# Attention main loop: P·V split by key rows instead of query columns, PE issue order rearranged by row half, completion semaphores split to match

A Trainium2 kernel in raw Bass, reviewed for correctness before it was run.

## The reference

~~~python
import numpy as np
import jax
import jax.numpy as jnp
def _softmax(x, axis=-1):
    return jax.nn.softmax(x, axis=axis)
def _gelu(x):
    return jax.nn.gelu(x, approximate=True)
def _silu(x):
    return jax.nn.silu(x)
def _sigmoid(x):
    return jax.nn.sigmoid(x)
def _layernorm(x, axis=-1, eps=1e-05):
    m = jnp.mean(x, axis=axis, keepdims=True)
    v = jnp.var(x, axis=axis, keepdims=True)
    return (x - m) / jnp.sqrt(v + eps)
def _scatter_add(tgt, idx, src, axis=0):
    return tgt.at[idx].add(src)
def _segment_sum(src, seg, n):
    return jax.ops.segment_sum(src, seg, n)
kernel_name = 'mk_cond_resid_d2_seqx_r4_6558fc'
def setup_inputs(seed: int=0):
    np.random.seed(seed)
    _w = jnp.asarray
    def _rec_inputs():
        import jax
        import jax.numpy as jnp
        _rk = jax.random.key(seed)
        x = -0.0003929 + 0.9999 * jax.random.normal(jax.random.fold_in(_rk, 1), (2, 1024, 256), jnp.float32)
        _lenS = 1024 - jax.random.randint(jax.random.fold_in(_rk, 7), (2,), 0, max(1, 1024 // 4) + 1, jnp.int32)
        _lenS2 = 1024 - jax.random.randint(jax.random.fold_in(_rk, 8), (2,), 0, max(1, 1024 // 4) + 1, jnp.int32)
        cond_256 = -0.0209273 + 1.04763 * jax.random.normal(jax.random.fold_in(_rk, 11), (2, 64), jnp.float32)
        return (x, cond_256)
    x, cond_256 = _rec_inputs()
    def _L0_cond_setup():
        import jax, jax.numpy as jnp
        import numpy as np
        EPS = 1e-08
        def hamilton(q1, q2):
            w1, x1, y1, z1 = (q1[..., i, :] for i in range(4))
            w2, x2, y2, z2 = (q2[..., i, :] for i in range(4))
            w = w1 * w2 - x1 * x2 - y1 * y2 - z1 * z2
            x = w1 * x2 + x1 * w2 + y1 * z2 - z1 * y2
            y = w1 * y2 - x1 * z2 + y1 * w2 + z1 * x2
            z = w1 * z2 + x1 * y2 - y1 * x2 + z1 * w2
            return jnp.stack([w, x, y, z], axis=-2)
        def _normalize(q):
            return q / jnp.sqrt(jnp.sum(q * q, axis=0, keepdims=True) + EPS)
        key = jax.random.key(seed)
        k1, k2, k3, k4 = jax.random.split(key, 4)
        B, T, d_model = (4, 1024, 256)
        quat_dim = d_model // 4
        x = jax.random.normal(k1, (B, T, d_model), dtype=jnp.float32)
        q_left = jax.random.normal(k2, (4, quat_dim), dtype=jnp.float32)
        q_right = jax.random.normal(k3, (4, quat_dim), dtype=jnp.float32)
        spectral_gate = jax.random.uniform(k4, (1, 1, 1, quat_dim), dtype=jnp.float32)
        return {'x': x, 'q_left': q_left, 'q_right': q_right, 'spectral_gate': spectral_gate}
    _L0_cond_all = _L0_cond_setup()
    _L0_cond_in = {k: v for k, v in _L0_cond_all.items() if k in ('q_right', 'spectral_gate')}
    del _L0_cond_all
    def _L1_cond_setup():
        import jax, jax.numpy as jnp
        import numpy as np
        D_MODEL = 256
        D_T = 64
        N_HEADS = 16
        HIDDEN = 4 * D_MODEL
        EPS = 1e-06
        def _tc_rmsnorm(x, t, gw, gb, bw, bb):
            g = (t @ gw.T + gb)[:, None, :]
            b = (t @ bw.T + bb)[:, None, :]
            inv_rms = jax.lax.rsqrt(jnp.mean(x * x, axis=-1, keepdims=True) + EPS)
            return g * x * inv_rms + b
        def _attention(x, Wq, Wk, Wv, Wo):
            B, L, D = x.shape
            H = N_HEADS
            dh = D // H
            scale = np.sqrt(dh).astype(np.float32)
            q = (x @ Wq.T).reshape(B, L, H, dh)
            k = (x @ Wk.T).reshape(B, L, H, dh)
            v = (x @ Wv.T).reshape(B, L, H, dh)
            attn = jnp.einsum('blhd,bmhd->bhlm', q, k) / scale
            p = jax.nn.softmax(attn, axis=-1)
            o = jnp.einsum('bhlm,bmhd->blhd', p, v).reshape(B, L, D)
            return o @ Wo.T
        def _swiglu(x, gate_w, hid_w, out_w):
            return jax.nn.silu(x @ gate_w.T) * (x @ hid_w.T) @ out_w.T
        key = jax.random.key(seed)
        ks = jax.random.split(key, 20)
        B, L = (8, 256)
        s_d = 1.0 / np.sqrt(D_MODEL)
        s_t = 1.0 / np.sqrt(D_T)
        s_h = 1.0 / np.sqrt(HIDDEN)
        return {'x': jax.random.normal(ks[0], (B, L, D_MODEL), jnp.float32), 't': jax.random.normal(ks[1], (B, D_T), jnp.float32), 'Wq': jax.random.normal(ks[2], (D_MODEL, D_MODEL), jnp.float32) * s_d, 'Wk': jax.random.normal(ks[3], (D_MODEL, D_MODEL), jnp.float32) * s_d, 'Wv': jax.random.normal(ks[4], (D_MODEL, D_MODEL), jnp.float32) * s_d, 'Wo': jax.random.normal(ks[5], (D_MODEL, D_MODEL), jnp.float32) * s_d, 'g1w': jax.random.normal(ks[6], (D_MODEL, D_T), jnp.float32) * s_t, 'g1b': jnp.ones((D_MODEL,), jnp.float32), 'b1w': jax.random.normal(ks[7], (D_MODEL, D_T), jnp.float32) * s_t, 'b1b': jnp.zeros((D_MODEL,), jnp.float32), 'g2w': jax.random.normal(ks[8], (D_MODEL, D_T), jnp.float32) * s_t, 'g2b': jnp.ones((D_MODEL,), jnp.float32), 'b2w': jax.random.normal(ks[9], (D_MODEL, D_T), jnp.float32) * s_t, 'b2b': jnp.zeros((D_MODEL,), jnp.float32), 'gate_w': jax.random.normal(ks[10], (HIDDEN, D_MODEL), jnp.float32) * s_d, 'hid_w': jax.random.normal(ks[11], (HIDDEN, D_MODEL), jnp.float32) * s_d, 'out_w': jax.random.normal(ks[12], (D_MODEL, HIDDEN), jnp.float32) * s_h}
    _L1_cond_all = _L1_cond_setup()
    _L1_cond_in = {k: v for k, v in _L1_cond_all.items() if k in ('Wq', 'Wk', 'Wv', 'Wo', 'g1w', 'g1b', 'b1w', 'b1b', 'g2w', 'g2b', 'b2w', 'b2b', 'gate_w', 'hid_w', 'out_w')}
    del _L1_cond_all
    return {'x': x, 'cond_256': cond_256, 'L0_cond_q_right': _L0_cond_in['q_right'], 'L0_cond_spectral_gate': _L0_cond_in['spectral_gate'], 'L1_cond_Wq': _L1_cond_in['Wq'], 'L1_cond_Wk': _L1_cond_in['Wk'], 'L1_cond_Wv': _L1_cond_in['Wv'], 'L1_cond_Wo': _L1_cond_in['Wo'], 'L1_cond_g1w': _L1_cond_in['g1w'], 'L1_cond_g1b': _L1_cond_in['g1b'], 'L1_cond_b1w': _L1_cond_in['b1w'], 'L1_cond_b1b': _L1_cond_in['b1b'], 'L1_cond_g2w': _L1_cond_in['g2w'], 'L1_cond_g2b': _L1_cond_in['g2b'], 'L1_cond_b2w': _L1_cond_in['b2w'], 'L1_cond_b2b': _L1_cond_in['b2b'], 'L1_cond_gate_w': _L1_cond_in['gate_w'], 'L1_cond_hid_w': _L1_cond_in['hid_w'], 'L1_cond_out_w': _L1_cond_in['out_w']}
def reference(x, cond_256, L0_cond_q_right, L0_cond_spectral_gate, L1_cond_Wq, L1_cond_Wk, L1_cond_Wv, L1_cond_Wo, L1_cond_g1w, L1_cond_g1b, L1_cond_b1w, L1_cond_b1b, L1_cond_g2w, L1_cond_g2b, L1_cond_b2w, L1_cond_b2b, L1_cond_gate_w, L1_cond_hid_w, L1_cond_out_w):
    import jax
    import jax.numpy as jnp
    def _L0_cond_ref(x, q_left, q_right, spectral_gate):
        import jax, jax.numpy as jnp
        import numpy as np
        EPS = 1e-08
        def hamilton(q1, q2):
            w1, x1, y1, z1 = (q1[..., i, :] for i in range(4))
            w2, x2, y2, z2 = (q2[..., i, :] for i in range(4))
            w = w1 * w2 - x1 * x2 - y1 * y2 - z1 * z2
            x = w1 * x2 + x1 * w2 + y1 * z2 - z1 * y2
            y = w1 * y2 - x1 * z2 + y1 * w2 + z1 * x2
            z = w1 * z2 + x1 * y2 - y1 * x2 + z1 * w2
            return jnp.stack([w, x, y, z], axis=-2)
        def _normalize(q):
            return q / jnp.sqrt(jnp.sum(q * q, axis=0, keepdims=True) + EPS)
        B, T, d_model = x.shape
        quat_dim = d_model // 4
        x_quat = x.reshape(B, T, 4, quat_dim)
        x_spectral = jnp.fft.fft(x_quat, axis=1)
        x_filtered = jnp.fft.ifft(x_spectral * spectral_gate, axis=1).real.astype(x.dtype)
        q_left_n = _normalize(q_left)
        q_right_n = _normalize(q_right)
        conj_sign = jnp.array([1.0, -1.0, -1.0, -1.0], dtype=x.dtype)[:, None]
        q_right_conj = q_right_n * conj_sign
        x_right = hamilton(x_filtered, q_right_conj)
        x_rotated = hamilton(q_left_n, x_right)
        return x_rotated.reshape(B, T, d_model)
    def _L1_cond_ref(x, t, Wq, Wk, Wv, Wo, g1w, g1b, b1w, b1b, g2w, g2b, b2w, b2b, gate_w, hid_w, out_w):
        import jax, jax.numpy as jnp
        import numpy as np
        D_MODEL = 256
        D_T = 64
        N_HEADS = 16
        HIDDEN = 4 * D_MODEL
        EPS = 1e-06
        def _tc_rmsnorm(x, t, gw, gb, bw, bb):
            g = (t @ gw.T + gb)[:, None, :]
            b = (t @ bw.T + bb)[:, None, :]
            inv_rms = jax.lax.rsqrt(jnp.mean(x * x, axis=-1, keepdims=True) + EPS)
            return g * x * inv_rms + b
        def _attention(x, Wq, Wk, Wv, Wo):
            B, L, D = x.shape
            H = N_HEADS
            dh = D // H
            scale = np.sqrt(dh).astype(np.float32)
            q = (x @ Wq.T).reshape(B, L, H, dh)
            k = (x @ Wk.T).reshape(B, L, H, dh)
            v = (x @ Wv.T).reshape(B, L, H, dh)
            attn = jnp.einsum('blhd,bmhd->bhlm', q, k) / scale
            p = jax.nn.softmax(attn, axis=-1)
            o = jnp.einsum('bhlm,bmhd->blhd', p, v).reshape(B, L, D)
            return o @ Wo.T
        def _swiglu(x, gate_w, hid_w, out_w):
            return jax.nn.silu(x @ gate_w.T) * (x @ hid_w.T) @ out_w.T
        x = x + _attention(_tc_rmsnorm(x, t, g1w, g1b, b1w, b1b), Wq, Wk, Wv, Wo)
        return x + _swiglu(_tc_rmsnorm(x, t, g2w, g2b, b2w, b2b), gate_w, hid_w, out_w)
    x = x + _L0_cond_ref(x, cond_256, L0_cond_q_right, L0_cond_spectral_gate)
    x = x + _L1_cond_ref(x, cond_256, L1_cond_Wq, L1_cond_Wk, L1_cond_Wv, L1_cond_Wo, L1_cond_g1w, L1_cond_g1b, L1_cond_b1w, L1_cond_b1b, L1_cond_g2w, L1_cond_g2b, L1_cond_b2w, L1_cond_b2b, L1_cond_gate_w, L1_cond_hid_w, L1_cond_out_w)
    return x
_drawn_inputs = setup_inputs
def setup_inputs(seed=0):
    import zlib
    import numpy as np
    out = dict(_drawn_inputs(seed))
    spreads = {'L1_cond_g1b': (1.0, 0.2),
     'L1_cond_b1b': (0.0, 0.1),
     'L1_cond_g2b': (1.0, 0.2),
     'L1_cond_b2b': (0.0, 0.1)}
    factors = {}
    for name, (base, spread) in spreads.items():
        noise = np.random.default_rng([zlib.crc32(name.encode()), seed]).standard_normal(out[name].shape)
        drawn = base * np.exp(spread * noise) if base else spread * noise
        out[name] = jnp.asarray(drawn.astype(out[name].dtype))
    for name, factor in factors.items():
        out[name] = (out[name] * factor).astype(out[name].dtype)
    return out
~~~

## The kernel before

This version passed the check below.

Parts that the change does not touch are left out, as marked.

~~~python
import concourse.bass as bass
from concourse import mybir
from contextlib import ExitStack
P = 128
BATCH, SEQ, D = 2, 1024, 256
HEADS, DH = 16, 16
HIDDEN = 1024
QUAT = D // 4
DT = 64
TOK = BATCH * SEQ
NT = TOK // P
CT = 4
CW = CT * P
NCH = NT // CT
BCH = NCH // BATCH
KT = D // P
GH = 4
NG = BATCH * HEADS // GH
LT = SEQ // P
HALF = 512
NHALF = SEQ // HALF
QT = HALF // P
VW = DH + 1
Q_PARTS = (0, 0, 1)
K_PARTS = (0, 1, 0)
PROD_ROWS = DH * len(K_PARTS)
ALL_ROWS = PROD_ROWS + 2
ROWS = 64
PAIRS = GH // 2
SLOTS = 3
EB = 3
PR = 8
LEAD = 12
HT = HIDDEN // P
DVE_CHUNKS = 3
DVE_NORMS = 2
DIRECT = 2
COEFS = 39
QEPS, NEPS = 1e-8, 1e-6
def build(nc, xt, cond, coef, wt, gwt, ft, out):
    f32, f32r, bf16 = mybir.dt.float32, mybir.dt.float32r, mybir.dt.bfloat16
    ALU, ACT, AX = mybir.AluOpType, mybir.ActivationFunctionType, mybir.AxisListType
    ctx = ExitStack()
    with ctx:
        def sb(name, shape, dt, scope=None):
            return (scope or ctx).enter_context(nc.sbuf_tensor(name, shape, dt))
        def sem(name):
            return ctx.enter_context(nc.semaphore(name))
# ... lines 49 to 88 left out
        prob = [sb(f"prob{i}", [P, HALF], f32, scope_b) for i in range(PR)]
        ot = sb("ot", [P, HALF], f32, scope_b)
        f_raw = sb("f_raw", [P, 2, 512], f32, scope_b)
        fw_hi = sb("fw_hi", [P, 2, KT, HIDDEN], f32r, scope_b)
# ... lines 93 to 108 left out
        psum = ctx.enter_context(nc.psum_tensor("psum", [P, 8, 512], f32))
        scr_qk = nc.dram_tensor("scr_qk", (2, 2, D, TOK), f32, kind="Internal").ap()
        scr_max = nc.dram_tensor("scr_max", (NG * NHALF, 2, GH * QT, P), f32, kind="Internal").ap()
        plan, bank_total = {}, [0] * 8
        before = {}
        def plan_tile(key, bank):
            before[key] = bank_total[bank]
            bank_total[bank] += 1
            plan[key] = (len(plan), bank, bank_total[bank])
        def qkv(c):
            return [("QK", c, j) for j in range(4)] + [("V", c, pair) for pair in range(2)]
        NSTEP = NG * NHALF * LT
        UNITS = NG * GH * LT
        GU = GH * LT
        HU = GH * QT
        T_AT = 2
        first_items = ([("max", u) for u in range(HU + T_AT)] + [("T", 0)]
                       + [("max", u) for u in range(HU + T_AT, HU + LEAD)])
        def unit(u):
            half, pair, t, e = u % GU // HU, u % HU // (2 * QT), u % (2 * QT) // 2, u % 2
            return u // GU, e, pair, half * QT + t
        def head_rows(e, n):
            return slice(ROWS * e, ROWS * e + n)
        HEAD_ORDER = ((0, 0), (0, 1), (1, 0), (1, 1))
        half_done = NSTEP // BATCH
        placed = {half_done + d: item for d, item in (
            (-4, ("a_T", 0, 0)), (-3, ("a_T", 0, 1)), (-1, ("WO", 0, 0)), (2, ("WO", 0, 1)),
            (5, ("a_T", 1, 0)), (7, ("a_T", 1, 1)), (10, ("WO", 1, 0)), (13, ("WO", 1, 1)),
            (15, ("y_T", 0, 0)), (18, ("y_T", 0, 1)), (23, ("y_T", 1, 0)), (26, ("y_T", 1, 1)))}
# ... lines 138 to 143 left out
        def max_items(step):
            first = HU + LEAD + 2 * step
            return [("max", first), ("max", first + 1)] if first < UNITS else []
        def side_items(step):
            items = []
            if step % LT == 1 and step > LT:
                items.append(("O", step // LT - 1))
            if step in placed:
                items.append(placed[step])
            first = HU + LEAD + 2 * step
            if first % HU == T_AT and first // HU - 1 < NG * NHALF:
                items.append(("T", first // HU - 1))
            return items
        last_output = ("O", NG * NHALF - 1)
        max_no = {}
        for item in [i for i in first_items if i[0] == "max"] + [i for step in range(NSTEP) for i in max_items(step)]:
            max_no[item] = len(max_no)
        e_no = {("S", 0, 0): 0, ("S", 0, 1): 1}
        for step in range(NSTEP):
            for item in ([("S", step, 2), ("S", step, 3)] + side_items(step)
                         + [("S", step + 1, i) for i in range(2) if step + 1 < NSTEP]):
                e_no[item] = len(e_no)
        maxima_first = 2
        early = [("W", 0), ("L0", 0), ("SC", 0), ("L0", 1), ("xs_T", 0), ("SC", 1), ("W", 1), ("L0", 2),
                 ("QK", 0, 0), ("QK", 0, 1), ("xs_T", 1), ("SC", 2)]
        early += [("SEL", w, pair, 0) for pair in range(PAIRS) for w in (1, 0)]
        early += [("V", 0, 0), ("QK", 1, 0), ("QK", 1, 1), ("V", 0, 1)]
        early += [("SEL", w, pair, 1) for pair in range(PAIRS) for w in (1, 0)]
        tail = [("L0", 3), ("SC", 3), ("QK", 0, 2), ("QK", 0, 3), ("xs_T", 2), ("V", 1, 0), ("V", 1, 1),
                ("QK", 1, 2), ("QK", 1, 3)] + qkv(2) + [("xs_T", 3)] + qkv(3)
        pending = list(first_items)
        prep = early + [("switch",)] + [("item", it) for it in pending[:maxima_first]]
        pending = pending[maxima_first:]
        for i, what in enumerate(tail):
            prep.append(what)
            take = -(-len(pending) // (len(tail) - i))
            prep += [("item", it) for it in pending[:take]]
            pending = pending[take:]
        def direct(c, j):
            return c < BCH and j < DIRECT
        qk_tiles = [step[1:] for step in prep if step[0] == "QK"]
        qk_no = {tile: i for i, tile in enumerate(qk_tiles)}
        rest_no = {tile: i for i, tile in enumerate(tile for tile in qk_tiles if not direct(*tile))}
        def part_buffer(c, j):
            return 4 + j if j < DIRECT and c % 2 else j
        ring, width = [0], [8]
        def plan_ring(key):
# ... lines 191 to 209 left out
        OUT_LAG = 2
# ... lines 211 to 216 left out
        for step in fin:
            if step[0] == "F":
                n = step[1]
                if n < len(ffn_units):
                    plan_ring(("gate", n))
                    plan_ring(("hid", n))
                if n >= OUT_LAG and ffn_units[n - OUT_LAG][1] == HT - 1:
                    for tt in range(CT):
                        plan_tile(("out", ffn_units[n - OUT_LAG][0], tt), tt)
# ... lines 226 to 248 left out
        xn_hi_ready = sem("xn_hi_ready")
        xn_lo_ready = sem("xn_lo_ready")
        part1_ready = sem("part1_ready")
        rest_ready = sem("rest_ready")
        parts_ready = sem("parts_ready")
        parts_saved = [sem(f"parts_saved{i}") for i in range(4 + DIRECT)]
        stack_loaded = [sem(f"stack_loaded{i}") for i in range(SLOTS)]
        max_loaded = [sem(f"max_loaded{i}") for i in range(NHALF * SLOTS)]
        nmax_saved = sem("nmax_saved")
        max_filled = sem("max_filled")
        max_used = sem("max_used")
        ones_loaded = sem("ones_loaded")
        o_cleared = sem("o_cleared")
        scores_filled = sem("scores_filled")
        e_used = sem("e_used")
        pv_done = sem("pv_done")
        o_copied = sem("o_copied")
        nmax_hi_ready = sem("nmax_hi_ready")
        nmax_split = sem("nmax_split")
        rsum_ready = sem("rsum_ready")
        o_normed = sem("o_normed")
        wo_added = sem("wo_added")
        at_hi_ready = sem("at_hi_ready")
        squares_done = sem("squares_done")
        x12_ready = sem("x12_ready")
# ... lines 274 to 295 left out
        def max_slot(item):
            s = 2 * (max_no[item] % 2)
            return psum[:, s:s + 2, :]
        def e_bank(*item):
            return psum[:, 4 + e_no[item] % EB, :]
        O_BANK = psum[:, 7, :]
        def gb_col(b, norm, off, kt):
# ... lines 303 to 310 left out
        def wait_item(eng, *item):
            eng.wait_ge(max_used, max_no[item] + 1)
        def wait_e_used(eng, *item):
            if item in (("T", 0), last_output):
                wait_evacuated(eng, *item)
            else:
                eng.wait_ge(e_used, e_no[item] + 1)
        def last_o_of(c):
            return NHALF * (NG // BATCH * (c // BCH + 1) - 1) + c % BCH
        def fw_dst(n, part):
            r, i = n // 2, n % 2
            if r < 4:
# ... lines 323 to 325 left out
        def wait_cut(eng, *item):
            eng.wait_ge(cut_ready, cut_no[item] + 1)
        def cut_dst(item, part):
            hi_lo = (at_hi, at_lo) if item[0] == "a_T" else (yn_hi[item[1]], yn_lo[item[1]])
            return hi_lo[part][:, item[2], :]
        def wait_saved(eng, j, c):
            count = c // 2 + 1 if j < DIRECT else c + 1
            eng.wait_ge(parts_saved[part_buffer(c, j)], 16 * count)
        def wait_preparation(eng):
            wait_filled(eng, *last_use[NCH - 1][1])
            eng.wait_ge(parts_ready, len(rest_no))
            for j in range(4):
                wait_saved(eng, j, NCH - 1)
# ... lines 339 to 341 left out
        def _(sp):
            sp.dma_start(qc[:, :], coef).then_inc(coef_loaded, 16)
            def load_x(c):
                sp.dma_start(x_t[c % 2][:, :, :], xt[c].rearrange("p (k t) -> p k t", k=KT)).then_inc(x_loaded[c], 16)
            load_x(1)
            sp.dma_start(gw[:, :, :], gwt).then_inc(cond_loaded, 16)
            sp.dma_start(cond_bc[:, :, :], cond.partition_broadcast(P)).then_inc(cond_loaded, 16)
            def copy_ones():
                for pair in range(PAIRS):
                    for c in range(BCH):
                        wait_evacuated(sp, "SEL", 1, pair, c)
                for i in range(1, SLOTS):
                    for e in range(2):
                        rows = slice(ROWS * e + PROD_ROWS, ROWS * e + ALL_ROWS)
                        sp.dma_start(k_st[i][rows, :, :].bitcast(f32), k_st[0][rows, :, :].bitcast(f32)
                                     ).then_inc(ones_loaded, 16)
            def save_parts(c, j):
                if direct(c, j):
                    wait_evacuated(sp, "QK", c, j)
                else:
                    sp.wait_ge(parts_ready, rest_no[c, j] + 1)
                ch = (j // 2) * P
                sp.dma_start(scr_qk[j % 2, :, ch:ch + P, c * CW:(c + 1) * CW].rearrange("a p t -> p a t"),
                             qk_parts[part_buffer(c, j)][:, :, :].bitcast(f32)
                             ).then_inc(parts_saved[part_buffer(c, j)], 16)
            def load_stack(g):
                b, hg = g // (NG // BATCH), g % (NG // BATCH)
                if g >= SLOTS:
                    sp.wait_ge(pv_done, (g - SLOTS + 1) * NHALF * LT)
                for j in (hg // 2 * 2, hg // 2 * 2 + 1):
                    for c in range(BCH):
                        wait_saved(sp, j, b * BCH + c)
                ch, tok = slice(hg * GH * DH, (hg + 1) * GH * DH), slice(b * SEQ, (b + 1) * SEQ)
                for w, (stack, parts) in enumerate(((q_st, Q_PARTS), (k_st, K_PARTS))):
                    for i, part in enumerate(parts):
                        src = scr_qk[w, part, ch, tok].rearrange("(p e d) t -> e d p t", e=2, d=DH)
                        for e in range(2):
                            row = ROWS * e + DH * i
                            sp.dma_start(stack[g % SLOTS][row:row + DH, :, :].bitcast(f32), src[e]
                                         ).then_inc(stack_loaded[g % SLOTS], 16)
            def load_max(n):
                slot, half = n // NHALF % SLOTS, n % NHALF
                sp.wait_ge(nmax_split, n + 1)
                sp.dma_start(scr_max[n].rearrange("a r l -> r a l"), nmax_t[:, :, :].bitcast(f32)).then_inc(nmax_saved, 16)
                sp.wait_ge(nmax_saved, 16 * (n + 1))
                src = scr_max[n].rearrange("a (e p t) l -> e a p (t l)", e=2, p=PAIRS)
                for e in range(2):
                    sp.dma_start(q_st[slot][ROWS * e + PROD_ROWS:ROWS * e + ALL_ROWS, :, half * HALF:(half + 1) * HALF
                                            ].bitcast(f32), src[e]
                                 ).then_inc(max_loaded[NHALF * slot + half], 16)
            for step in prep:
                what, rest = step[0], step[1:]
                if what == "L0" and rest[0] + 2 < NCH:
                    wait_filled(sp, "L0", rest[0], 1)
                    load_x(rest[0] + 2)
                elif what == "QK":
# ... lines 398 to 400 left out
                    elif rest == (1, 3):
                        load_stack(2)
                elif step == ("item", ("max", 1)):
                    copy_ones()
                elif step == ("item", ("T", 0)):
                    load_max(0)
            for g in range(1, NG):
                if SLOTS <= g + 1 < NG:
                    load_stack(g + 1)
                load_max(NHALF * g - 1)
                load_max(NHALF * g)
            load_max(NHALF * NG - 1)
            def store(c, first, last):
                for tt in range(first, last):
                    wait_evacuated(sp, "out", c, tt)
                rows = slice((c % BCH) * CW + first * P, (c % BCH) * CW + last * P)
                sp.dma_start(out[c // BCH, rows, :].rearrange("(t p) d -> p t d", p=P),
# ... lines 418 to 420 left out
            for tt in range(CT):
                store(NCH - 1, tt, tt + 1)
            sp.wait_ge(stored, 16 * (NCH - 1 + CT))
        @block.gpsimd
        def _(pool):
# ... lines 426 to 434 left out
            nc.gpsimd.tensor_tensor(small[:, 10:12], small[:, 6:8], neg_half[:, 0:2], ALU.pow).then_inc(norms_rooted, 1)
            nc.gpsimd.memset(v_sb[:, :, :, DH:VW], 1.0).then_inc(consts_ready, 1)
            def low_weights(i):
                pool.wait_ge(w_hi_ready, i + 1)
# ... lines 439 to 553 left out
        def _(act):
# ... lines 555 to 568 left out
            def norm_affine(norm, c, kt):
# ... lines 570 to 572 left out
                if norm and c == BCH:
                    act.wait_ge(cut_ready, len(cuts))
                elif norm:
                    act.wait_ge(yn_lo_ready, KT * (c - BCH - 1) + kt + 1)
# ... lines 577 to 582 left out
            def part1(c, j):
                n = rest_no.get((c, j))
                wait_filled(act, "QK", c, j)
                if c >= (2 if j < DIRECT else 1):
                    wait_saved(act, j, c - (2 if j < DIRECT else 1))
                scale = 1.0 if j % 2 else DH ** -0.5
                nc.scalar.activation(qk_parts[part_buffer(c, j)][:, 0, :], bank_of("QK", c, j), ACT.Copy, scale=scale
# ... lines 590 to 599 left out
            for step in prep:
# ... lines 601 to 636 left out
                elif what == "V":
# ... lines 638 to 641 left out
                    wait_filled(act, "V", c, pair)
                    nc.scalar.activation(v_sb[:, t:t + 2, :, 0:DH],
                                         bank_of("V", c, pair).rearrange("p (t h d) -> p t h d", t=2, d=DH),
                                         ACT.Copy).then_inc(free_sem("V", c, pair), 1)
                elif step == ("item", ("T", 0)):
                    wait_filled(act, "T", 0)
                    copy_maxima(0, bank_of("T", 0)).then_inc(free_sem("T", 0), 1)
            def copy_outputs(n, src):
                if n:
                    act.wait_ge(o_normed, n)
                o = src.rearrange("p (t h d) -> p t h d", t=CT, h=GH)
                return nc.scalar.activation(o_raw[:, :, :, :], o[:, :, :, 0:VW], ACT.Copy)
            def side_item(item):
                act.wait_ge(scores_filled, e_no[item] + 1)
                src = e_bank(*item)
                if item[0] == "T":
                    ins = copy_maxima(item[1], src)
                elif item[0] == "O":
                    ins = copy_outputs(item[1], src)
                elif item[0] == "WO":
                    t = item[1] * CT + 2 * item[2]
                    ins = nc.scalar.activation(attn[:, t:t + 2, :], src.rearrange("p (t d) -> p t d", t=2), ACT.Copy)
                else:
                    i = cut_no[item]
                    if i >= 2:
                        wait_cut(act, *cuts[i - 2])
                    if item[0] == "y_T":
                        ins = nc.scalar.activation(yn_f[:, i % 2, :], src, ACT.Identity,
                                                   scale=gb_col(item[1] // BCH, 1, 0, item[2]),
                                                   bias=gb_col(item[1] // BCH, 1, 1, item[2]))
                    else:
                        ins = nc.scalar.activation(yn_f[:, i % 2, :], src, ACT.Copy)
                ins.then_inc(e_used, 1)
            wait_preparation(act)
            for s in range(NSTEP + 1):
                if s < NSTEP:
                    for h in range(GH):
                        act.wait_ge(scores_filled, e_no["S", s, h] + 1)
                        if s >= PR // GH and h == 0:
                            act.wait_ge(pv_done, s - PR // GH + 1)
                        nc.scalar.activation(prob[(GH * s + h) % PR][:, :], e_bank("S", s, h), ACT.Exp
                                             ).then_inc(e_used, 1)
                if s and s % LT == 0:
                    o = s // LT - 1
                    act.wait_ge(pv_done, s)
                    if o:
                        act.wait_ge(scores_filled, e_no["O", o - 1] + 1)
                    nc.scalar.activation(ot[:, :], O_BANK, ACT.Copy).then_inc(o_copied, 1)
                for item in side_items(s) if s < NSTEP else []:
                    side_item(item)
                if s in square_steps:
                    c, pair = square_steps[s]
                    act.wait_ge(wo_added, 2 * c + pair + 1)
                    for i in range(2):
                        sum_squares(1, c * CT + 2 * pair + i, attn[:, c * CT + 2 * pair + i, :])
                if s in fw_loads:
# ... lines 698 to 706 left out
            for step in fin:
# ... lines 708 to 722 left out
                elif what == "F":
                    n = rest[0]
                    if n < len(ffn_units):
                        wait_filled(act, "gate", n)
                        if n >= 2:
# ... lines 728 to 733 left out
        def _(dve):
# ... lines 735 to 744 left out
            for pair in range(PAIRS):
                heads = ident[:, 2 * DH * pair:2 * DH * (pair + 1)].rearrange("p (e d) -> p e d", e=2).unsqueeze(2)
                for w, parts in enumerate((Q_PARTS, K_PARTS)):
                    for part in range(2):
# ... lines 749 to 751 left out
                        nc.vector.tensor_copy(dst[:, :, at[0]:at[-1] + 1:step, :],
                                              heads.to_broadcast([P, 2, len(at), DH])).then_inc(sel_ready, 1)
            dve.wait_ge(coef_loaded, 16)
            link(nc.vector.tensor_tensor(small[:, 0:6], qc[:, 0:6], qc[:, 0:6], ALU.mult))
# ... lines 756 to 790 left out
            def mean_squares(norm, c):
                t = slice(c * CT, (c + 1) * CT)
                nc.vector.tensor_scalar(ms[:, norm, t], sumsq[:, norm, t], 1.0 / D, NEPS, ALU.mult, ALU.add
                                        ).then_inc(ms_ready, 1)
            def scale_tokens(norm, c, src, dst, ready):
                dve.wait_ge(inv_ready, NCH * norm + c + 1)
                for i in range(CT):
                    n = c * CT + i
                    last = nc.vector.tensor_scalar(dst[:, i, :], src[:, n, :], inv_rms[:, norm, n:n + 1], None,
                                                   ALU.mult)
                last.then_inc(ready, 1)
            def item_of_max_slot(item):
                what, n = item[0], item[1]
                slot = max_slot(item)
                dve.wait_ge(max_filled, max_no[item] + 1)
                if what == "max":
                    b, (_, e, pair, t) = n // HU % 2, unit(n)
                    t %= QT
                    nc.vector.tensor_reduce(out=nmax[:, b, e, pair, t:t + 1], in_=slot, axis=AX.XY, op=ALU.max,
                                            negate=True).then_inc(max_used, 1)
            def reciprocal_sums(n):
                wait_e_used(dve, "O", n)
                if n:
                    dve.wait_ge(o_normed, n)
                nc.vector.reciprocal(rsum[:, :, :, :], o_raw[:, :, :, DH:VW]).then_inc(rsum_ready, 1)
            for step in prep:
                what, rest = step[0], step[1:]
# ... lines 818 to 824 left out
                elif what == "SC":
# ... lines 826 to 828 left out
                    if c < DVE_CHUNKS:
# ... lines 830 to 833 left out
                        scale_tokens(0, c, x1, xs[c % 2], xs_ready)
                elif what == "xs_T" and rest[0] < DVE_NORMS:
                    c = rest[0]
                    for kt in range(KT):
# ... lines 838 to 858 left out
            if prep_total[7]:
                dve.wait_ge(evacuated[7], prep_total[7])
            nc.vector.memset(O_BANK, 0.0).then_inc(o_cleared, 1)
            wait_preparation(dve)
            for s in range(NSTEP):
# ... lines 864 to 914 left out
        def _(pe):
            def blocks(dst, srcs):
                for i, src in enumerate(srcs):
                    last = nc.tensor.transpose(dst[:, i * P:(i + 1) * P], src, ident[:, :])
                return last
            def transposes(key, srcs):
# ... lines 921 to 926 left out
            def project_out(dst, pair):
                for i in range(2):
                    t = slice((2 * pair + i) * P, (2 * pair + i + 1) * P)
                    last = split_product(dst[:, i * D:(i + 1) * D],
                                         [(at_hi[:, kt, t], at_lo[:, kt, t]) for kt in range(KT)],
                                         [(wo_hi[:, kt, :], wo_lo[:, kt, :]) for kt in range(KT)])
                return last
            def split_product(dst, stationary, moving, first=True, last=True):
                passes = [(s, m) for (sh, sl), (mh, ml) in zip(stationary, moving)
                          for s, m in ((sl, mh), (sh, ml), (sh, mh))]
                for i, (s, m) in enumerate(passes):
                    ins = nc.tensor.matmul(dst, s, m, start=first and i == 0, stop=last and i == len(passes) - 1)
                return ins
            pe.wait_ge(consts_ready, 1)
# ... lines 941 to 944 left out
            def operands_loaded(g):
                loads = g // SLOTS + (1 if g % SLOTS else 0)
                if loads:
                    pe.wait_ge(stack_loaded[g % SLOTS], 16 * 4 * len(K_PARTS) * loads)
            def scores_to_max(item, half):
                g, e, pair, lt = unit(item[1])
                rows = head_rows(e, PROD_ROWS)
                return nc.tensor.matmul(max_slot(item)[:, half, :], q_st[g % SLOTS][rows, pair, lt * P:(lt + 1) * P],
                                        k_st[g % SLOTS][rows, pair, half * 512:(half + 1) * 512],
                                        start=True, stop=True)
            def max_around(item, step, heads):
                pe.wait_ge(max_used, max_no[item] - 1)
                if item[1] % GU == 0:
                    operands_loaded(item[1] // GU)
                scores_to_max(item, 0)
                for i in heads:
                    scores(step, i)
                scores_to_max(item, 1).then_inc(max_filled, 1)
            def do_item(item):
                n = item[1]
                if max_no[item] >= 2:
                    pe.wait_ge(max_used, max_no[item] - 1)
                else:
                    for i in range(4):
                        pe.wait_ge(evacuated[i], before_items[i])
                if n % GU == 0:
                    operands_loaded(n // GU)
                if n < GU and n % (2 * QT) == 0:
                    half, pair = n // HU, n % HU // (2 * QT)
                    for c in range(BCH):
                        wait_evacuated(pe, "SEL", 1, pair, c)
                    wait_evacuated(pe, "SEL", 0, pair, half)
                scores_to_max(item, 0)
                last = scores_to_max(item, 1)
                last.then_inc(max_filled, 1)
            def transpose_maxima(n, dst):
                wait_item(pe, "max", HU * n + HU - 1)
                return nc.tensor.transpose(dst[0:HU, 0:P], nmax[:, n % 2, :, :, :].rearrange("p e a t -> p (e a t)"),
                                           ident[:, :])
            def transpose_outputs(n, dst):
                pe.wait_ge(o_copied, n + 1)
                return blocks(dst, [ot[:, t * P:(t + 1) * P] for t in range(CT)])
            def attn_blocks(c, kt):
                pe.wait_ge(o_normed, last_o_of(c) + 1)
                return a_blocks(c, kt)
            def do_side(item):
                what, n = item[0], item[1]
                pe.wait_ge(e_used, e_no[item] - EB + 1)
                dst = e_bank(*item)
                if what == "T":
                    last = transpose_maxima(n, dst)
                elif what == "O":
                    last = transpose_outputs(n, dst)
                elif what == "a_T":
                    last = blocks(dst, attn_blocks(n, item[2]))
                elif what == "WO":
                    wait_cut(pe, "a_T", n, 1)
                    last = project_out(dst, item[2])
                else:
                    pe.wait_ge(ys_ready, n + 1)
                    last = blocks(dst, y_blocks(item[2]))
                last.then_inc(scores_filled, 1)
            def scores(s, i):
                g, half, kt = s // (NHALF * LT), s // LT % NHALF, s % LT
                n = e_no["S", s, i]
                e, pair = HEAD_ORDER[i]
                rows = head_rows(e, ALL_ROWS)
                if n >= EB:
                    pe.wait_ge(e_used, n - EB + 1)
                if s % LT == 0 and i == 0:
                    pe.wait_ge(max_loaded[NHALF * (g % SLOTS) + half], 16 * 2 * (g // SLOTS + 1))
                nc.tensor.matmul(e_bank("S", s, i), k_st[g % SLOTS][rows, pair, kt * P:(kt + 1) * P],
                                 q_st[g % SLOTS][rows, pair, half * HALF:(half + 1) * HALF],
                                 start=True, stop=True).then_inc(scores_filled, 1)
            def values(s, part):
                g, kt = s // (NHALF * LT), s % LT
                b, hg = g // (NG // BATCH), g % (NG // BATCH)
                cols = slice(part * (HALF // 2), (part + 1) * (HALF // 2))
                pe.wait_ge(e_used, e_no["S", s, 3] + 1)
                if kt == 0 and part == 0:
                    if s:
                        pe.wait_ge(o_copied, s // LT)
                    else:
                        pe.wait_ge(o_cleared, 1)
                for i, (e, pair) in enumerate(HEAD_ORDER):
                    h = 2 * pair + e
                    last = nc.tensor.matmul(O_BANK[32 * h:32 * h + VW, cols], v_sb[:, b * LT + kt, hg * GH + h, :],
                                            prob[(GH * s + i) % PR][:, cols], start=kt == 0 and part == 0,
                                            stop=kt == LT - 1, skip_group_check=True)
                if part == 1:
                    last.then_inc(pv_done, 1)
            for step in prep:
                what, rest = step[0], step[1:]
                if what == "L0":
                    c = rest[0]
                    if c == 0:
                        pe.wait_ge(rot_ready, 1)
                    pe.wait_ge(x_loaded[c], 16)
                    for pair in range(2):
                        wait_bank(pe, "L0", c, pair)
                        for i in range(2):
                            t = 2 * pair + i
                            for kt in range(KT):
                                last = nc.tensor.matmul(bank_of("L0", c, pair)[:, i * D:(i + 1) * D],
                                                        x_t[c % 2][:, kt, t * P:(t + 1) * P], rot[:, kt, :],
                                                        start=kt == 0, stop=kt == KT - 1)
# ... lines 1051 to 1056 left out
                elif what == "QK":
# ... lines 1058 to 1061 left out
                    hi, lo = xn_hi[c % 2], xn_lo[c % 2]
                    cols = slice((j // 2) * P, (j // 2 + 1) * P)
                    wait_bank(pe, "QK", c, j)
                    split_product(bank_of("QK", c, j),
                                  [(w_hi[:, j % 2, kt, cols], w_lo[:, j % 2, kt, cols]) for kt in range(KT)],
                                  [(hi[:, kt, :], lo[:, kt, :]) for kt in range(KT)]).then_inc(tile_filled, 1)
                elif what == "V":
# ... lines 1069 to 1072 left out
                    for i in range(2):
                        t = slice((2 * pair + i) * P, (2 * pair + i + 1) * P)
                        last = split_product(bank_of("V", c, pair)[:, i * D:(i + 1) * D],
                                             [(hi[:, kt, t], lo[:, kt, t]) for kt in range(KT)],
                                             [(w_hi[:, 2, kt, :], w_lo[:, 2, kt, :]) for kt in range(KT)])
                    last.then_inc(tile_filled, 1)
                elif what == "SEL":
                    w, pair, c = rest
                    pe.wait_ge(sel_ready, 1 + 4 * PAIRS)
                    wait_evacuated(pe, "QK", c, w)
                    wait_bank(pe, *step)
                    parts = qk_parts[part_buffer(c, w)]
                    nc.tensor.matmul(bank_of(*step), sel[:, pair, w, 0, :], parts[:, 0, :], start=True, stop=False)
                    nc.tensor.matmul(bank_of(*step), sel[:, pair, w, 1, :], parts[:, 1, :], start=False, stop=True
                                     ).then_inc(tile_filled, 1)
                elif step == ("item", ("T", 0)):
                    wait_bank(pe, "T", 0)
                    transpose_maxima(0, bank_of("T", 0)).then_inc(tile_filled, 1)
                elif what == "item":
                    do_item(rest[0])
            for i in range(4, 8):
                pe.wait_ge(evacuated[i], prep_total[i])
            pe.wait_ge(ones_loaded, 16 * 2 * (SLOTS - 1))
            pe.wait_ge(w_lo_ready, 4)
            for s in range(NSTEP + 1):
                items = max_items(s) if s < NSTEP else []
                pair = len(items) >= 2 and items[0][0] == items[-1][0] == "max"
                if s == 0:
                    for i in range(2):
                        scores(s, i)
                if s >= 1:
                    values(s - 1, 0)
                if s < NSTEP:
                    if pair:
                        max_around(items[0], s, (2, 3))
                    else:
                        for i in (2, 3):
                            scores(s, i)
                for item in side_items(s) if s < NSTEP else []:
                    do_side(item)
                if s >= 1:
                    values(s - 1, 1)
                if s + 1 < NSTEP:
                    if pair:
                        max_around(items[-1], s + 1, (0, 1))
                    else:
                        for i in (0, 1):
                            scores(s + 1, i)
                elif pair:
                    do_item(items[-1])
            pe.wait_ge(e_used, len(e_no))
            for step in fin:
                what, rest = step[0], step[1:]
                if what == "a_T":
                    transposes(("a_T", *rest), attn_blocks(*rest))
                    continue
                if what == "WO":
                    c, pair = rest
                    for kt in range(KT):
# ... lines 1132 to 1146 left out
                if n == OUT_LAG:
                    pe.wait_ge(max_used, len(max_no))
                if n < len(ffn_units):
                    c, ht = ffn_units[n]
                    if n == 0:
                        pe.wait_ge(cut_ready, len(cuts))
                        pe.wait_ge(fw_ready, len(fw_steps))
                    if ht == 0 and c >= BCH:
                        pe.wait_ge(yn_lo_ready, KT * (c - BCH + 1))
                    cols = slice(ht * P, (ht + 1) * P)
                    for w, name in enumerate(("gate", "hid")):
                        wait_bank(pe, name, n)
# ... lines 1159 to 1198 left out
def kernel(**inputs):
# ... lines 1200 to 1211 left out
    for name, value in laid.items():
        arrays[f"in_{name}"] = _np.ascontiguousarray(value)
        args.append(nc.dram_tensor(f"in_{name}", value.shape, _mybir.dt.from_np(value.dtype), kind="ExternalInput").ap())
    args.append(nc.dram_tensor("out_x", (BATCH, SEQ, D), _mybir.dt.float32, kind="ExternalOutput").ap())
# ... lines 1216 to 1219 left out
~~~

## The change

Scores and row-maximum products already use only half of the PE rows, because each head's operands sit in partitions 0–63 or 64–127. The change makes the value products half-height as well: part 0 contracts keys 0–63 and part 1 keys 64–127, each over all 512 queries, accumulating into the same output bank. The issue order is rearranged so that each value half is issued beside scores and maxima on the other row half, which is why the head order inside `unit` is flipped. Completion is counted per row half (`max_filled[e]`, `scores_filled[e]`), side items get their own semaphore, and `pv_upper`/`pv_done` keep the two value halves from writing bank 7 together.

~~~diff
--- before.py
+++ after.py
@@ -124,9 +124,9 @@
         T_AT = 2
         first_items = ([("max", u) for u in range(HU + T_AT)] + [("T", 0)]
                        + [("max", u) for u in range(HU + T_AT, HU + LEAD)])
         def unit(u):
-            half, pair, t, e = u % GU // HU, u % HU // (2 * QT), u % (2 * QT) // 2, u % 2
+            half, pair, t, e = u % GU // HU, u % HU // (2 * QT), u % (2 * QT) // 2, 1 - u % 2
             return u // GU, e, pair, half * QT + t
         def head_rows(e, n):
             return slice(ROWS * e, ROWS * e + n)
         HEAD_ORDER = ((0, 0), (0, 1), (1, 0), (1, 1))
@@ -162,8 +162,11 @@
         for step in range(NSTEP):
             for item in ([("S", step, 2), ("S", step, 3)] + side_items(step)
                          + [("S", step + 1, i) for i in range(2) if step + 1 < NSTEP]):
                 e_no[item] = len(e_no)
+        side_no = {}
+        for item in [i for step in range(NSTEP) for i in side_items(step)]:
+            side_no[item] = len(side_no)
         maxima_first = 2
         early = [("W", 0), ("L0", 0), ("SC", 0), ("L0", 1), ("xs_T", 0), ("SC", 1), ("W", 1), ("L0", 2),
                  ("QK", 0, 0), ("QK", 0, 1), ("xs_T", 1), ("SC", 2)]
         early += [("SEL", w, pair, 0) for pair in range(PAIRS) for w in (1, 0)]
@@ -254,14 +257,16 @@
         parts_saved = [sem(f"parts_saved{i}") for i in range(4 + DIRECT)]
         stack_loaded = [sem(f"stack_loaded{i}") for i in range(SLOTS)]
         max_loaded = [sem(f"max_loaded{i}") for i in range(NHALF * SLOTS)]
         nmax_saved = sem("nmax_saved")
-        max_filled = sem("max_filled")
+        max_filled = [sem(f"max_filled{e}") for e in range(2)]
         max_used = sem("max_used")
         ones_loaded = sem("ones_loaded")
         o_cleared = sem("o_cleared")
-        scores_filled = sem("scores_filled")
+        scores_filled = [sem(f"scores_filled{e}") for e in range(2)]
+        side_filled = sem("side_filled")
         e_used = sem("e_used")
+        pv_upper = sem("pv_upper")
         pv_done = sem("pv_done")
         o_copied = sem("o_copied")
         nmax_hi_ready = sem("nmax_hi_ready")
         nmax_split = sem("nmax_split")
@@ -366,9 +371,9 @@
                              ).then_inc(parts_saved[part_buffer(c, j)], 16)
             def load_stack(g):
                 b, hg = g // (NG // BATCH), g % (NG // BATCH)
                 if g >= SLOTS:
-                    sp.wait_ge(pv_done, (g - SLOTS + 1) * NHALF * LT)
+                    sp.wait_ge(pv_done, GH * (g - SLOTS + 1) * NHALF * LT)
                 for j in (hg // 2 * 2, hg // 2 * 2 + 1):
                     for c in range(BCH):
                         wait_saved(sp, j, b * BCH + c)
                 ch, tok = slice(hg * GH * DH, (hg + 1) * GH * DH), slice(b * SEQ, (b + 1) * SEQ)
@@ -651,9 +656,9 @@
                     act.wait_ge(o_normed, n)
                 o = src.rearrange("p (t h d) -> p t h d", t=CT, h=GH)
                 return nc.scalar.activation(o_raw[:, :, :, :], o[:, :, :, 0:VW], ACT.Copy)
             def side_item(item):
-                act.wait_ge(scores_filled, e_no[item] + 1)
+                act.wait_ge(side_filled, side_no[item] + 1)
                 src = e_bank(*item)
                 if item[0] == "T":
                     ins = copy_maxima(item[1], src)
                 elif item[0] == "O":
@@ -675,18 +680,19 @@
             wait_preparation(act)
             for s in range(NSTEP + 1):
                 if s < NSTEP:
                     for h in range(GH):
-                        act.wait_ge(scores_filled, e_no["S", s, h] + 1)
+                        e, pair = HEAD_ORDER[h]
+                        act.wait_ge(scores_filled[e], PAIRS * s + pair + 1)
                         if s >= PR // GH and h == 0:
-                            act.wait_ge(pv_done, s - PR // GH + 1)
+                            act.wait_ge(pv_done, GH * (s - PR // GH + 1))
                         nc.scalar.activation(prob[(GH * s + h) % PR][:, :], e_bank("S", s, h), ACT.Exp
                                              ).then_inc(e_used, 1)
                 if s and s % LT == 0:
                     o = s // LT - 1
-                    act.wait_ge(pv_done, s)
+                    act.wait_ge(pv_done, GH * s)
                     if o:
-                        act.wait_ge(scores_filled, e_no["O", o - 1] + 1)
+                        act.wait_ge(side_filled, side_no["O", o - 1] + 1)
                     nc.scalar.activation(ot[:, :], O_BANK, ACT.Copy).then_inc(o_copied, 1)
                 for item in side_items(s) if s < NSTEP else []:
                     side_item(item)
                 if s in square_steps:
@@ -801,9 +807,9 @@
                 last.then_inc(ready, 1)
             def item_of_max_slot(item):
                 what, n = item[0], item[1]
                 slot = max_slot(item)
-                dve.wait_ge(max_filled, max_no[item] + 1)
+                dve.wait_ge(max_filled[unit(item[1])[1]], item[1] // 2 + 1)
                 if what == "max":
                     b, (_, e, pair, t) = n // HU % 2, unit(n)
                     t %= QT
                     nc.vector.tensor_reduce(out=nmax[:, b, e, pair, t:t + 1], in_=slot, axis=AX.XY, op=ALU.max,
@@ -951,16 +957,14 @@
                 rows = head_rows(e, PROD_ROWS)
                 return nc.tensor.matmul(max_slot(item)[:, half, :], q_st[g % SLOTS][rows, pair, lt * P:(lt + 1) * P],
                                         k_st[g % SLOTS][rows, pair, half * 512:(half + 1) * 512],
                                         start=True, stop=True)
-            def max_around(item, step, heads):
+            def fill_maximum(item):
                 pe.wait_ge(max_used, max_no[item] - 1)
                 if item[1] % GU == 0:
                     operands_loaded(item[1] // GU)
                 scores_to_max(item, 0)
-                for i in heads:
-                    scores(step, i)
-                scores_to_max(item, 1).then_inc(max_filled, 1)
+                scores_to_max(item, 1).then_inc(max_filled[unit(item[1])[1]], 1)
             def do_item(item):
                 n = item[1]
                 if max_no[item] >= 2:
                     pe.wait_ge(max_used, max_no[item] - 1)
@@ -975,9 +979,9 @@
                         wait_evacuated(pe, "SEL", 1, pair, c)
                     wait_evacuated(pe, "SEL", 0, pair, half)
                 scores_to_max(item, 0)
                 last = scores_to_max(item, 1)
-                last.then_inc(max_filled, 1)
+                last.then_inc(max_filled[unit(item[1])[1]], 1)
             def transpose_maxima(n, dst):
                 wait_item(pe, "max", HU * n + HU - 1)
                 return nc.tensor.transpose(dst[0:HU, 0:P], nmax[:, n % 2, :, :, :].rearrange("p e a t -> p (e a t)"),
                                            ident[:, :])
@@ -1002,9 +1006,9 @@
                     last = project_out(dst, item[2])
                 else:
                     pe.wait_ge(ys_ready, n + 1)
                     last = blocks(dst, y_blocks(item[2]))
-                last.then_inc(scores_filled, 1)
+                last.then_inc(side_filled, 1)
             def scores(s, i):
                 g, half, kt = s // (NHALF * LT), s // LT % NHALF, s % LT
                 n = e_no["S", s, i]
                 e, pair = HEAD_ORDER[i]
@@ -1014,26 +1018,28 @@
                 if s % LT == 0 and i == 0:
                     pe.wait_ge(max_loaded[NHALF * (g % SLOTS) + half], 16 * 2 * (g // SLOTS + 1))
                 nc.tensor.matmul(e_bank("S", s, i), k_st[g % SLOTS][rows, pair, kt * P:(kt + 1) * P],
                                  q_st[g % SLOTS][rows, pair, half * HALF:(half + 1) * HALF],
-                                 start=True, stop=True).then_inc(scores_filled, 1)
+                                 start=True, stop=True).then_inc(scores_filled[e], 1)
             def values(s, part):
                 g, kt = s // (NHALF * LT), s % LT
                 b, hg = g // (NG // BATCH), g % (NG // BATCH)
-                cols = slice(part * (HALF // 2), (part + 1) * (HALF // 2))
-                pe.wait_ge(e_used, e_no["S", s, 3] + 1)
-                if kt == 0 and part == 0:
-                    if s:
+                keys = slice(ROWS * part, ROWS * (part + 1))
+                if part == 0:
+                    pe.wait_ge(e_used, e_no["S", s, 3] + 1)
+                    if kt:
+                        pe.wait_ge(pv_done, GH * s)
+                    elif s:
                         pe.wait_ge(o_copied, s // LT)
                     else:
                         pe.wait_ge(o_cleared, 1)
+                else:
+                    pe.wait_ge(pv_upper, GH * (s + 1))
                 for i, (e, pair) in enumerate(HEAD_ORDER):
                     h = 2 * pair + e
-                    last = nc.tensor.matmul(O_BANK[32 * h:32 * h + VW, cols], v_sb[:, b * LT + kt, hg * GH + h, :],
-                                            prob[(GH * s + i) % PR][:, cols], start=kt == 0 and part == 0,
-                                            stop=kt == LT - 1, skip_group_check=True)
-                if part == 1:
-                    last.then_inc(pv_done, 1)
+                    nc.tensor.matmul(O_BANK[32 * h:32 * h + VW, :], v_sb[keys, b * LT + kt, hg * GH + h, :],
+                                     prob[(GH * s + i) % PR][keys, :], start=kt == 0 and part == 0,
+                                     stop=kt == LT - 1 and part == 1).then_inc(pv_done if part else pv_upper, 1)
             for step in prep:
                 what, rest = step[0], step[1:]
                 if what == "L0":
                     c = rest[0]
@@ -1095,32 +1101,27 @@
             pe.wait_ge(ones_loaded, 16 * 2 * (SLOTS - 1))
             pe.wait_ge(w_lo_ready, 4)
             for s in range(NSTEP + 1):
                 items = max_items(s) if s < NSTEP else []
-                pair = len(items) >= 2 and items[0][0] == items[-1][0] == "max"
                 if s == 0:
                     for i in range(2):
                         scores(s, i)
                 if s >= 1:
                     values(s - 1, 0)
                 if s < NSTEP:
-                    if pair:
-                        max_around(items[0], s, (2, 3))
-                    else:
-                        for i in (2, 3):
-                            scores(s, i)
+                    for i in (2, 3):
+                        scores(s, i)
+                if items:
+                    fill_maximum(items[0])
                 for item in side_items(s) if s < NSTEP else []:
                     do_side(item)
                 if s >= 1:
                     values(s - 1, 1)
                 if s + 1 < NSTEP:
-                    if pair:
-                        max_around(items[-1], s + 1, (0, 1))
-                    else:
-                        for i in (0, 1):
-                            scores(s + 1, i)
-                elif pair:
-                    do_item(items[-1])
+                    for i in (0, 1):
+                        scores(s + 1, i)
+                if items:
+                    fill_maximum(items[1])
             pe.wait_ge(e_used, len(e_no))
             for step in fin:
                 what, rest = step[0], step[1:]
                 if what == "a_T":
~~~

## The check

The check is the build for the chip, then a run in the instruction-level simulator with its race detector on. The run must end, and the outputs must be finite and agree with the reference within bounds. The ways it can end:

A. it passes
B. a data race: two accesses to the same memory (SBUF, PSUM or DRAM) that nothing orders, a PSUM bank conflict among them
C. a semaphore race: a wait that different increments can meet, or an increment or clear that is not ordered with a wait and can change what the wait sees
D. deadlock or hang: instructions wait on each other for ever, whether the build finds the cycle, the simulator stops, or the run times out
E. NaN or inf turns up in an output or on the way
F. wrong values: finite, but they differ from the reference by more than the check allows
G. a read of memory that was never written or still holds another tile's data, or an access out of bounds
H. the build refuses the kernel: no space, an operand or instruction that the hardware rules do not allow, or a check of the builder such as low-precision accumulation
I. the chip stops the program with an error

## The review, before the run

**O_BANK, bank 7 (riskiest).** Both halves write the same partitions, and the Trainium skill's PSUM page says different row tiles must not write one bank × quadrant together.
- Part 1 waits `pe.wait_ge(pv_upper, GH * (s + 1))`. That is all four part-0 increments of steps 0..s.
- The next part 0 waits `pv_done >= GH * s` when `kt` is nonzero.
- At `kt == 0` it waits `o_copied >= s // LT`. ACT raises that only after `act.wait_ge(pv_done, GH * s)`. Step 0 waits `o_cleared`.
- The four heads write quadrants 0, 32, 64 and 96, so running them side by side is allowed.

**Accumulation flags.** `start` is set only at `kt == 0 and part == 0` and now covers all 512 columns of the head's quadrant. Part 1 therefore adds onto set bits. `stop` is on the last part 1. The old form wrote the second column half without a start and needed `skip_group_check`; the new form is a regular group per quadrant. Four groups stay open in one bank, which is safe if the group check separates quadrants, as the zero region does. Rows 17–31 of each quadrant keep the memset zeros.

**pv_done, now 4 per step.**
- The `prob` ring: ACT at step s waits `GH * (s - 1)`, so step s-2, the previous user of those four buffers, is finished in both halves.
- Step s-1's increments cannot stand in for missing ones, since its part 0 first waits for the full earlier total.
- `load_stack` is scaled by `GH`, and so is the `ot` copy. The final value is 512, below what `e_used` already reaches.

**scores_filled[e].** `HEAD_ORDER` gives e=0 for i=0,1 and e=1 for i=2,3. Each list entry receives two increments per step in pair order, matching `PAIRS * s + pair + 1`.

**max_filled[e].** Units are issued in order. An even u has e=1 and an odd u has e=0, so the count after u is `u // 2 + 1` for its own e, as DVE waits. `max_no` equals u, so banks 0–1 always take e=1 and banks 2–3 always e=0. Reuse waits `max_used >= max_no - 1`.

**side_filled.** `side_no` is built in the same order as `do_side` issues. `O` 0..14 are all present; the last `ot` copy (o=15) looks up `("O", 14)`, placed at step 121.

**E banks.** `e_no` and its three-bank rotation are unchanged. `n - EB + 1` still proves the previous occupant evacuated, and ACT's order (four exponentials, then side items) matches `e_no`.

**Head flip.** `nmax[:, b, e, pair, t:t + 1]` is indexed by the returned e, and every block of 16 units still covers all (e, pair, t). The transpose and `load_max` see the same layout. The SEL waits at n = 0, 8, 16, 24 precede both heads of each block.

**Deadlock.** `fill_maximum` now follows the two scores it used to enclose. Its second half already came after them, so DVE gains no new dependency. `T` needs units up to `first - 3`, filled one step earlier. Both PE self-waits refer to matmuls already issued. `max_items` ends at step 113 with units 254 and 255, so `items` is always empty or has two entries and dropping `do_item` loses nothing.

**Operands.** `v_sb[keys, ...]` and `prob[...][keys, :]` start on the same partition, 0 or 64, with 64 rows. A 512-column moving operand and one full bank are at the limit, not past it. Scores already used row offset 64, and the old values already used column offsets up to 96.

**Numerics.** The 128-key sum becomes two accumulated 64-key sums in fp32 PSUM, a harmless reordering.

Least trust: `values`, for the 64-row by 32-column tile and the removed `skip_group_check`, then the cross-half ordering on bank 7. The counts close the ordering.

Chances: A 77%, B 6%, C 4%, D 3%, E 1%, F 2%, G 1%, H 5%, I 1%.

Forecast: A

## The result

The version passed the check. It also gave the right result on a Trainium2 chip.

## Why

The run ended, the outputs agreed with the reference, and a Trainium2 chip gave the right result. No other run of this version is shown. The reasons below come from the code.

**Bank 7.** `values(s, 0)` reads partitions 0–63 and `values(s, 1)` reads 64–127, and both write the same rows of `O_BANK`. The PSUM page of the Trainium skill reports that writes from different row tiles into one bank × quadrant collide.
- Within a step, part 1 waits on `pe.wait_ge(pv_upper, GH * (s + 1))`, the total of every part 0 matmul so far.
- Between steps, part 0 waits on `pe.wait_ge(pv_done, GH * s)`.
- At `kt == 0` past step 0 (step 0 waits on `o_cleared`) it waits on `o_copied`, which ACT raises only after `act.wait_ge(pv_done, GH * s)`.

Both waits are for full totals, so the order in which the four heads finish does not matter. Without the `pv_upper` wait, no wait shown would keep the two halves of a step from overlapping (not run).

**Accumulation.** `start=kt == 0 and part == 0` fires once per head in each half of each group. It covers all 512 columns of the head's quadrant, so part 1 adds to it. If the flag had been `kt == 0` alone, part 1 would on a chip have overwritten the first 64 keys' share (not run). The four heads write from partitions 0, 32, 64 and 96, so no start clears another head's bits. The simulator accepted the groups without `skip_group_check`.

**Rescaled counts.** `pv_done` now rises by four per step, and every reader shown carries `GH`. For `load_stack(3)` the wait is 4 · 1 · 2 · 8 = 64, the end of group 0's 16 steps. Without the factor it would be 16, reached after four steps, and slot 0 could be reloaded while later steps still read it (not run). The `prob` ring waits for `GH * (s - PR // GH + 1)`, which is `GH * (s - 1)`: step s-2, the last user of those four buffers, is finished.

**Split counts.** `HEAD_ORDER` puts i = 0, 1 on e = 0 and i = 2, 3 on e = 1. Each `scores_filled[e]` therefore gets two increments per step in pair order, as `PAIRS * s + pair + 1` expects. Units alternate e, so unit u is number `u // 2 + 1` on its own `max_filled`. Producer and consumer both take the index from `unit(...)[1]`, so the flip cannot separate them. `side_no` is built from `side_items(step)`, the list that `do_side` and `side_item` also walk. A consumer still counting side items by `e_no` would have waited for a value never reached (not run).

**Work that can overlap.** Part 0 uses partitions 0–63; scores 2 and 3 and an even unit, issued beside it, are on e = 1, from partition 64. Part 1 uses partitions 64–127; the next step's scores 0 and 1 and an odd unit, issued beside it, are on e = 0, from partition 0. Their outputs are in bank 7, banks 4–6 and banks 0–3. The flip in `unit` gives this pairing; `nmax[:, b, e, pair, t:t + 1]` is addressed by the returned e, so the layout is unchanged.

**End of the maxima.** There are 256 units, 28 of them in `first_items`, and two are added per step until step 113. `items` thus has two entries or none, and `items[1]` is safe.

The evidence does not settle whether each split semaphore was necessary or only convenient. It also does not show whether the new order saves time. The DVE main loop is among the lines left out, so its side rests on the passing run.

## On a chip

A simulator pass may leave open whether row tiles that really overlap on the array ever write one bank × quadrant together, which the Trainium skill's PSUM page says ends in error 1004 or, for very narrow outputs, silently wrong sums. Here the code's `pv_upper`, `pv_done` and `o_copied` waits forbid it in bank 7, and the reported chip run gave the right result. How many chip runs were made, and how fast the kernel was, is not shown.

## The review in hindsight

The forecast was right. The deciding step was the treatment of bank 7: it recognised that two row tiles now write the same quadrants and followed the waits across the step boundary and the `kt == 0` boundary. Recounting `pv_done` at each reader closed another possible failure.

There is one slip in the deadlock paragraph. It says that `T` "needs units up to `first - 3`, filled one step earlier". Step s fills units 28 + 2s and 29 + 2s, so `first - 3` is filled two steps earlier. At step 3 the item `T` 1 needs unit 31, which step 1 fills. The error lies on the safe side and does not touch the conclusion.

The review left 5% on the build refusing the kernel, and named the removed `skip_group_check` among the things it trusted least. The code alone could not close that; the result did.

## What to carry to other kernels

When a contraction is split over PE row halves that accumulate into one PSUM bank, look for a full-count wait, direct or through another engine, or an explicit drain in both directions: first half to second, and second half to the next step's first. Check that, in each accumulation group, the start flag fires only on the first half of the group's first step. When a semaphore begins to rise by more per step, recompute every wait on it with numbers, including those on other engines, such as a DMA queue reusing a buffer. When one semaphore is split by an index, check that producer and consumer derive the index and the ordinal from the same function or list.
